# A change to a kernel

A Trainium2 kernel in raw Bass. Each change is traced through the code before it is run; then its result is given, and at the end why.

## The inputs

From the reference program:

~~~python
kernel_name = 'mk_adaln_d1_jaxref_r8_e0be88'
~~~

The reference program's inputs, by name, type and shape:

~~~text
L0_attn_x: float32 [2, 2048, 128]
L0_attn_W_in: float32 [128, 512]
L0_attn_conv_w: float32 [256, 1, 4]
L0_attn_conv_b: float32 [256]
L0_attn_W_xp: float32 [256, 40]
L0_attn_W_dt: float32 [8, 256]
L0_attn_dt_bias: float32 [256]
L0_attn_A_log: float32 [256, 16]
L0_attn_D_skip: float32 [256]
L0_attn_W_out: float32 [256, 128]
L0_ffn_Wq: float32 [128, 128]
L0_ffn_routers: float32 [255, 128]
L0_ffn_leaf_keys: float32 [256, 128]
L0_ffn_leaf_values: float32 [256, 128]
L0_ffn_Wout_w: float32 [128, 128]
L0_ffn_Wout_b: float32 [128]
L0_c: float32 [2, 128]
L0_wmod: float32 [128, 768]
~~~

## The kernel

This version passes the check below. Parts that the changes do not touch are left out, as marked.

~~~python
import math
import concourse.bass as bass
from concourse import mybir
from contextlib import ExitStack
def kernel_body(
    nc: bass.Bass,
    x: bass.AP,
    W_in: bass.AP,
    conv_w: bass.AP,
    conv_b: bass.AP,
    W_xp: bass.AP,
    W_dt: bass.AP,
    dt_bias: bass.AP,
    A_log: bass.AP,
    D_skip: bass.AP,
    W_out: bass.AP,
    Wq: bass.AP,
    routers: bass.AP,
    leaf_values: bass.AP,
    Wo: bass.AP,
    Wo_b: bass.AP,
    c: bass.AP,
    wmod: bass.AP,
    out: bass.AP,
):
    f32 = mybir.dt.float32
    bf16 = mybir.dt.bfloat16
    ALU = mybir.AluOpType
    ACT = mybir.ActivationFunctionType
    P = 128
    BATCH, L, DM = x.shape
    DI = W_out.shape[0]
    HALVES = DI // P
    R = W_dt.shape[0]
    N = (W_xp.shape[1] - R) // 2
    TAPS = conv_w.shape[2]
    HALO = TAPS - 1
    T = 512
    TILES = T // P
    CHUNKS = L // T
    GROUPS = BATCH * CHUNKS
    STEPS = N * HALVES
    K = GROUPS * STEPS
    NODES = routers.shape[0]
    LEAVES = leaf_values.shape[0]
    DEPTH = LEAVES.bit_length() - 1
    EPS = 1e-5
    THETA = 2.0 ** -5
    LOG_KNEE = math.log1p(THETA)
    GATE_MIN = 0.25
    QUARTERS = 4
    NQ = N // QUARTERS
    B_HI, C_ROW, B_MID, B_LO = 0, N, 64, 96
    PAIRS = K // HALVES
    RB, RY, RD, RP, RW = 3, HALVES, 6, 5, 2
    RM = {"f": 2, "t": 1}
    AHEAD_EXP, AHEAD_FILL, AHEAD_DBU, LAG_SUM = 5, 5, 2, 5
    N_STATS, N_XHAT = 5, 7
    F_SILU, F_ABS, F_SP, F_POLY, F_DELTA, F_DU = 10, (13, 15), (16, 17, 18, 20), (20, 21, 23), 24, (25, 26)
    F_HI, F_R1, F_MID, F_R2, F_LO = 18, 19, 21, 22, 24
    T_GATE, T_ADD, T_STATS, T_RSTD, T_XHAT = ((4, 5), (4, 5)), (14, 11), (15, 12), (16, 13), (18, 14)
    U_TANH, U_SIG, U_LEAF = (F_SILU, 0), (12, 1), ((13, 14, 15, 16, 17, 18), (2, 3, 4, 5, 6, 7))
    U_FIN = (28, 26)
    JOBS = {
        "f": {("xp", 0): (1, (0, 1), ()), ("xp", 1): (1, (2, 3), ()), ("z", 0): (1, (7,), ()),
              ("z", 1): (1, (8,), ()), ("dt", 0): (1, (11, 12), ()), ("dt", 1): (1, (13, 14), ()),
              ("xd", 0): (1, (15, 16), ()), ("tr", 0): (2, (28,), ())},
        "t": {("yt", 0): (-1, (6,), (6,)), ("yt", 1): (-1, (8,), (8,)), ("out", 0): (-1, (10, 11), (10,)),
              ("tr", 0): (-1, (19,), (15,)), ("pt", 0): (-2, (21,), (21,)), ("pt", 1): (-2, (23,), (23,)),
              ("ff", 0): (-2, (25, 26), (25,)), ("node", 0): (-1, (28,), (17,)),
              ("node", 1): (-1, (30,), (19,))},
    }
    BY_DVE = {"out", "ff"}
    WARM_START = 10
    WARM = {(-2, 28): 2, (-1, 10): 12, (-1, 18): 24}
    WARM.update({(GROUPS, s): 1 for s in range(6, 26)})
    WARM.update({(GROUPS, 12): 9, (GROUPS, 15): 4, (GROUPS, 17): 4, (GROUPS + 1, 20): 24})
    FIRST, LAST = -2, GROUPS + 1
    job_at, read_at, reads = {}, {"f": [], "t": []}, {}
    for side in JOBS:
        for g in range(FIRST, LAST + 1):
            for (name, part), (off, *steps) in sorted(JOBS[side].items(), key=lambda job: job[1][1 + (g >= GROUPS)]):
                if 0 <= g + off < GROUPS:
                    job_at[side, name, part, g + off] = len(read_at[side])
# ... lines 85 to 88 left out
    with ctx:
        def sb(name, shape, dt=f32):
            return ctx.enter_context(nc.sbuf_tensor(name, shape, dt))
        def sem(name):
            return ctx.enter_context(nc.semaphore(name))
        ident = sb("ident", [P, P])
        sel = sb("sel", [P, N, P], bf16)
        ones = sb("ones", [P, P])
        idle = sb("idle", [P, T], bf16)
        half_col = sb("half_col", [P, 1])
        neg_third_col = sb("neg_third_col", [P, 1])
        neg_log_knee = sb("neg_log_knee", [P, 1])
        w_in = sb("w_in", [P, 2 * DI])
        w_xp = sb("w_xp", [P, HALVES, P])
        w_dt = sb("w_dt", [R, DI])
        dtb = sb("dtb", [P, HALVES])
        w_xdt = sb("w_xdt", [P, HALVES, DI])
# ... lines 106 to 133 left out
        zu = sb("zu", [P, 2, 2 * HALVES, T])
        delta = sb("delta", [P, 2, HALVES, T])
        du = sb("du", [P, 2, HALVES, T])
        b_parts = sb("b_parts", [P, 2, T], bf16)
        f_bn = sb("f_bn", [P, TILES, 6])
        f_mv = sb("f_mv", [P, TILES, 2])
        f_ve = sb("f_ve", [P, TILES])
        f_rs = sb("f_rs", [P, TILES])
        f_xhat = sb("f_xhat", [P, TILES, DM])
        f_hT = sb("f_hT", [P, HALO + T])
        xd = sb("xd", [P, T])
        b_rest = sb("b_rest", [P, T])
        sp_abs = sb("sp_abs", [P, HALVES, T])
        sp_e = sb("sp_e", [P, HALVES, T])
        sp_t = sb("sp_t", [P, HALVES, T])
        sp_ln = sb("sp_ln", [P, HALVES, T])
        yg = sb("yg", [P, HALVES, T])
        ygT = sb("ygT", [P, HALVES, T])
# ... lines 152 to 165 left out
        w_dtin_t = t_xhat[0:R, 0:HALVES, :].rearrange("r h e -> r (h e)")
# ... lines 167 to 170 left out
        bb = [ctx.enter_context(nc.psum_tensor(f"bb{i}", [P, T], f32)) for i in range(RB)]
        yb = [ctx.enter_context(nc.psum_tensor(f"yb{i}", [P, T], f32)) for i in range(RY)]
        mb = {side: [ctx.enter_context(nc.psum_tensor(f"m{side}{i}", [P, T], f32)) for i in range(RM[side])]
              for side in RM}
        c_dram = nc.dram_tensor("c_dram", [GROUPS, N, T], f32, kind="Internal").ap()
# ... lines 176 to 181 left out
        s_const = sem("constants_made")
# ... lines 183 to 200 left out
        s_read = {("f", "act"): sem("f_product_read_by_act"), ("t", "act"): sem("t_product_read_by_act"),
                  ("t", "dve"): sem("t_product_read_by_dve")}
# ... lines 203 to 207 left out
        s_wdtt = sem("dt_weights_transposed")
        s_wdtc = sem("dt_weights_copied")
        s_wdtp = sem("dt_weights_multiplied")
        s_wdt = sem("dt_weights_ready")
        s_modc = sem("mod_columns_ready")
        s_fvar = sem("f_var_ready")
        s_frs = sem("f_rstd_ready")
        s_fxh = sem("f_xhat_ready")
        s_silu = sem("silu_done")
        s_hi = sem("b_hi_ready")
        s_r1 = sem("b_rest1_ready")
        s_mid = sem("b_mid_ready")
        s_r2 = sem("b_rest2_ready")
        s_lo = sem("b_parts_ready")
        s_poly = sem("softplus_series_ready")
# ... lines 223 to 235 left out
        block = ctx.enter_context(nc.Block())
        def job(side, name, part, g):
            n = job_at[side, name, part, g]
            return n, mb[side][n % RM[side]]
        def read_step(side, name, part, late):
            return JOBS[side][name, part][1 + late][-1] + 1
        def wait_job(eng, side, name, part, g):
            eng.wait_ge(s_job[side], job_at[side, name, part, g] + 1)
        def wait_read(eng, side, name, part, g):
            _, by, count = read_at[side][job_at[side, name, part, g]]
            eng.wait_ge(s_read[side, by], count)
        def wait_bank(eng, side, n):
            if n >= RM[side]:
                _, by, count = read_at[side][n - RM[side]]
                eng.wait_ge(s_read[side, by], count)
        def saves(pair):
            g, n = divmod(pair, N)
            return (g // CHUNKS) * (CHUNKS - 1) * N + (g % CHUNKS) * N + (n if saved(pair) else 0)
        def saved(pair):
            return pair // N % CHUNKS < CHUNKS - 1
        n_mod, n_conv, n_front, n_rest = 2, 3, 7, 9
        def leaf_products(eng, level, side):
            n = 1 << level
            child = prob[level % 2][:, :, 0:2 * n].rearrange("p i (n two) -> p i n two", two=2)
            node = go_r[:, :, n - 1:2 * n - 1]
            parent = prob[(level + 1) % 2][:, :, 0:n] if level else ones[:, 0:TILES].unsqueeze(2)
            if side:
                return eng.tensor_tensor(child[:, :, :, 1], parent, node, ALU.mult)
            return eng.tensor_tensor(child[:, :, :, 0], parent, child[:, :, :, 1], ALU.subtract)
        @block.sync
        def _(sp):
            count = {s_wmod: 0, s_wcv: 0, s_wfront: 0, s_w: 0}
            def load(dst, src, which=s_w):
                count[which] += 1
                sp.dma_start(dst, src, allow_slow_non_contiguous=True).then_inc(which, 16)
            def load_x(g):
                b, ch = divmod(g, CHUNKS)
                sp.dma_start(xs[:, g * TILES:(g + 1) * TILES, :],
                             x[b, ch * T:(ch + 1) * T, :].rearrange("(i p) d -> p i d", p=P)).then_inc(s_x if g else s_x0, 16)
            load_x(0)
            load(c_col[:, :], c.rearrange("b k -> k b"), s_wmod)
# ... lines 277 to 301 left out
            for g in range(-1, LAST + 1):
                f, u = g + 1, g - 2
                if f < GROUPS:
                    wait_read(sp, "f", "xd", 0, f)
                    sp.dma_start(c_dram[f, :, :], xd[C_ROW:C_ROW + N, :]).then_inc(s_cst, 16)
                    sp.wait_ge(s_cst, 16 * (f + 1))
                    for q in range(QUARTERS):
# ... lines 309 to 313 left out
                if u >= 0:
                    b, ch = divmod(u, CHUNKS)
                    wait_read(sp, "t", "ff", 0, u)
                    sp.dma_start(out[b, ch * T:(ch + 1) * T, :].rearrange("(i p) d -> p i d", p=P),
                                 xs[:, u * TILES:(u + 1) * TILES, :]).then_inc(s_out, 16)
            sp.wait_ge(s_out, 16 * GROUPS)
        @block.gpsimd
        def _(pool):
            seq = 0
            def chain(ins):
                nonlocal seq
                seq += 1
                ins.then_inc(s_pool, 1)
                pool.wait_ge(s_pool, seq)
            nc.gpsimd.memset(idle[:, :], 1.0).then_inc(s_idle, 1)
            nc.gpsimd.memset(w_xp[:, :, :], 0.0).then_inc(s_wz, 1)
            nc.gpsimd.memset(rout[:, 1, :], 0.0).then_inc(s_rt, 1)
            chain(nc.gpsimd.memset(ident[:, :], 0.0))
            chain(nc.gpsimd.affine_select(out=ident[:, :], in_=ident[:, :], compare_op=ALU.not_equal, fill=1.0,
# ... lines 333 to 336 left out
            chain(nc.gpsimd.memset(ones[:, :], 1.0))
            nc.gpsimd.memset(zeros[:, :], 0.0).then_inc(s_const, 1)
            chain(nc.gpsimd.memset(sel[:, :, :], 0.0))
            for first in (B_HI, B_MID, B_LO):
                chain(nc.gpsimd.affine_select(out=sel[:, :, :], in_=sel[:, :, :], compare_op=ALU.not_equal,
                                              fill=1.0, base=-first, pattern=[[-1, N], [0, P]],
                                              channel_multiplier=1))
            nc.gpsimd.memset(half_col[:, :], 0.5).then_inc(s_const, 1)
            for g in range(-1, LAST + 1):
                f, u, late = g + 1, g - 2, g >= GROUPS
                front, leaf = f < GROUPS, 0 <= u < GROUPS
                for s in range(STEPS):
                    if 0 <= g < GROUPS and s % HALVES == HALVES - 1:
                        n = s // HALVES
                        pair, q = g * N + n, n // NQ
                        if n % NQ == 0:
                            pool.wait_ge(s_cld[q], 16 * (g + 1))
                        pool.wait_ge(s_scan, HALVES * (pair + 1))
                        if saved(pair):
                            pool.wait_ge(s_save, saves(pair) + 1)
                        hp = h[:, pair % RP, :, :]
                        nc.gpsimd.tensor_tensor(hp, hp, c_rows[:, q, n % NQ, :].unsqueeze(1).broadcast_to([P, HALVES, T]),
                                                ALU.mult).then_inc(s_hc, 1)
                    if front and s == F_R1:
                        pool.wait_ge(s_hi, f + 1)
                        nc.gpsimd.tensor_tensor(b_rest[:, :], xd[:, :], b_parts[:, f % 2, :],
                                                ALU.subtract).then_inc(s_r1, 1)
                    if front and s == F_R2:
                        pool.wait_ge(s_r1, f + 1)
                        pool.wait_ge(s_mid, f + 1)
                        nc.gpsimd.tensor_tensor(b_rest[:, :], b_rest[:, :], b_parts[:, f % 2, :],
                                                ALU.subtract).then_inc(s_r2, 1)
                    if front and s in F_DU:
                        half = F_DU.index(s)
                        pool.wait_ge(s_delta, HALVES * f + half + 1)
                        pool.wait_ge(s_silu, f + 1)
                        nc.gpsimd.tensor_tensor(du[:, f % 2, half, :], delta[:, f % 2, half, :],
                                                zu[:, f % 2, HALVES + half, :], ALU.mult).then_inc(s_du, 1)
                    if leaf and u < GROUPS - 1 and s in U_LEAF[late]:
                        at = U_LEAF[late].index(s)
                        if at == 0:
                            pool.wait_ge(s_sig, u + 1)
                            for level in range(DEPTH - 4):
                                chain(leaf_products(nc.gpsimd, level, 1))
# ... lines 381 to 384 left out
                        elif at == 4:
                            if u:
                                wait_job(pool, "t", "pt", 1, u - 1)
                            chain(leaf_products(nc.gpsimd, DEPTH - 1, 1))
                        else:
                            leaf_products(nc.gpsimd, DEPTH - 1, 0).then_inc(s_prob, 1)
        @block.scalar
        def _(act):
            seq = 0
            def chain(ins):
                nonlocal seq
                seq += 1
                ins.then_inc(s_aseq, 1)
                act.wait_ge(s_aseq, seq)
            def rstd(var, out_, done, done_sem):
                act.wait_ge(var, done)
                chain(nc.scalar.activation(out_[0][:, :], out_[1][:, :], ACT.Ln))
                nc.scalar.activation(out_[0][:, :], out_[0][:, :], ACT.Exp, scale=-0.5).then_inc(done_sem, 1)
            act.wait_ge(s_wmod, 16 * n_mod)
            nc.scalar.activation(c_silu[:, :], c_col[:, :], ACT.Silu).then_inc(s_csilu, 1)
            nc.scalar.preload_act_table_set("natural_log_exp_and_others")
            def softplus_parts(f, at):
                if at == 0:
                    return nc.scalar.activation(sp_e[:, :, :], sp_abs[:, :, :], ACT.Exp, scale=-1.0), s_aseq
                act.wait_ge(s_aseq, seq)
                if at == 1:
                    return nc.scalar.activation(sp_t[:, :, :], sp_e[:, :, :], ACT.Square, scale=0.5,
                                                bias=neg_third_col[:, :]), s_poly
                if at == 2:
                    return nc.scalar.activation(sp_ln[:, :, :], sp_e[:, :, :], ACT.Ln, bias=ones[:, 0:1]), s_aseq
                return nc.scalar.activation(sp_ln[:, :, :], sp_ln[:, :, :], ACT.Relu,
                                            bias=neg_log_knee[:, :]), s_sp
            for g in range(FIRST, LAST + 1):
# ... lines 418 to 420 left out
                for s in range(STEPS):
# ... lines 422 to 428 left out
                        if ke >= RD:
                            act.wait_ge(s_scan, ke - RD + 1)
                        if ke == 0:
                            act.wait_ge(s_aneg, 1)
                        nc.scalar.activation(dA[:, ke % RD, :], delta[:, ge % 2, half, :], ACT.Exp,
                                             scale=a_neg[:, half, n:n + 1]).then_inc(s_dA, 1)
                    if g == -1 and s == 4:
                        act.wait_ge(s_wfront, 16 * n_front)
                        act.wait_ge(s_w, 16 * n_rest)
                        act.wait_ge(s_const, 1)
                        nc.scalar.activation(a_neg[:, :, :], alog[:, :, :], ACT.Exp).then_inc(s_aexp, 1)
                    if norm and s == N_STATS:
                        rstd(s_fvar, (f_rs, f_ve), m2 + 1, s_frs)
                    if norm and s == read_step("f", "tr", 0, False):
                        fb2 = m2 // CHUNKS
                        if m2:
                            wait_job(act, "f", "z", 1, m2 - 1)
                        else:
                            act.wait_ge(s_const, 1)
                        if m2 % CHUNKS:
                            nc.scalar.activation(f_hT[:, 0:HALO], f_hT[:, T:T + HALO], ACT.Copy).then_inc(s_halo, 1)
                        else:
                            nc.scalar.activation(f_hT[:, 0:HALO], zeros[:, :], ACT.Copy).then_inc(s_halo, 1)
                        wait_job(act, "f", "tr", 0, m2)
                        if m2 == 0:
# ... lines 454 to 456 left out
                        nc.scalar.activation(f_hT[:, HALO:HALO + T], job("f", "tr", 0, m2)[1][:, :], ACT.Identity,
                                             scale=mod_col[:, 1, fb2:fb2 + 1],
                                             bias=mod_col[:, 0, fb2:fb2 + 1]).then_inc(s_read["f", "act"], 1)
                    for half in range(HALVES):
                        if front and s == read_step("f", "xp", half, False):
                            wait_job(act, "f", "xp", half, f)
                            nc.scalar.activation(zu[:, f % 2, HALVES + half, :], job("f", "xp", half, f)[1][:, :],
                                                 ACT.Identity,
                                                 bias=cbias[:, half:half + 1]).then_inc(s_read["f", "act"], 1)
                        if front and s == read_step("f", "z", half, False):
                            wait_job(act, "f", "z", half, f)
                            if f >= 2:
                                act.wait_ge(s_gate, HALVES * (f - 2) + half + 1)
                            nc.scalar.activation(zu[:, f % 2, half, :], job("f", "z", half, f)[1][:, :],
                                                 ACT.Copy).then_inc(s_read["f", "act"], 1)
                    if front and s == F_SILU:
                        wait_read(act, "f", "z", 1, f)
                        nc.scalar.activation(zu[:, f % 2, :, :], zu[:, f % 2, :, :], ACT.Silu).then_inc(s_silu, 1)
                    if leaf and s == U_TANH[late]:
                        wait_read(act, "t", "node", 1, u)
                        nc.scalar.activation(go_r[:, :, :], go_r[:, :, :], ACT.Tanh, scale=0.5).then_inc(s_tanh, 1)
                    if s == (F_SILU if front else U_TANH[late]) and (front or leaf and u < GROUPS - 1):
                        nc.scalar.preload_act_table_set("natural_log_exp_and_others")
                    if tail and late and s == T_XHAT[late]:
                        nc.scalar.preload_act_table_set("silu_and_others")
                    if leaf and s == U_SIG[late]:
                        act.wait_ge(s_tanh, u + 1)
                        nc.scalar.activation(go_r[:, :, :], go_r[:, :, :], ACT.Identity, scale=0.5,
                                             bias=half_col[:, :]).then_inc(s_sig, 1)
                    if front and s == read_step("f", "xd", 0, False):
                        wait_job(act, "f", "xd", 0, f)
                        if f:
                            act.wait_ge(s_cst, 16 * f)
                            act.wait_ge(s_r1, f)
                        nc.scalar.activation(xd[:, :], job("f", "xd", 0, f)[1][:, :],
                                             ACT.Copy).then_inc(s_read["f", "act"], 1)
                    if front and s == F_HI:
                        wait_read(act, "f", "xd", 0, f)
                        nc.scalar.activation(b_parts[:, f % 2, :], xd[:, :], ACT.Copy).then_inc(s_hi, 1)
                    if front and s == F_MID:
                        act.wait_ge(s_r1, f + 1)
                        nc.scalar.activation(b_parts[B_MID:P, f % 2, :], b_rest[B_MID:P, :],
                                             ACT.Copy).then_inc(s_mid, 1)
                    if front and s == F_LO:
                        act.wait_ge(s_r2, f + 1)
                        nc.scalar.activation(b_parts[B_LO:P, f % 2, :], b_rest[B_LO:P, :],
                                             ACT.Copy).then_inc(s_lo, 1)
                    if front and s in F_ABS:
                        half = F_ABS.index(s)
                        wait_job(act, "f", "dt", half, f)
                        bank = job("f", "dt", half, f)[1]
                        if f:
                            act.wait_ge(s_delta, HALVES * f)
                        nc.scalar.activation(delta[:, f % 2, half, :], bank[:, :], ACT.Relu,
                                             bias=dtb[:, half:half + 1])
                        nc.scalar.activation(sp_abs[:, half, :], bank[:, :], ACT.Abs,
                                             bias=dtb[:, half:half + 1]).then_inc(s_read["f", "act"], 1)
                    if front and s in F_SP:
                        at = F_SP.index(s)
# ... lines 516 to 522 left out
                    for half in range(HALVES):
                        if tail and s == read_step("t", "yt", half, late):
                            wait_job(act, "t", "yt", half, t)
                            nc.scalar.activation(ygT[:, half, :], job("t", "yt", half, t)[1][:, :],
                                                 ACT.Copy).then_inc(s_read["t", "act"], 1)
                    if tail and s == read_step("t", "tr", 0, late):
                        wait_job(act, "t", "tr", 0, t)
                        nc.scalar.activation(t_hT[:, :], job("t", "tr", 0, t)[1][:, :], ACT.Identity,
                                             scale=mod_col[:, 4, tb:tb + 1],
                                             bias=mod_col[:, 3, tb:tb + 1]).then_inc(s_read["t", "act"], 1)
                    for part in range(2):
                        if leaf and s == read_step("t", "pt", part, late):
# ... lines 535 to 537 left out
                            nc.scalar.activation(probT[:, part, :], job("t", "pt", part, u)[1][:, :],
                                                 ACT.Copy).then_inc(s_read["t", "act"], 1)
                        if tail and s == read_step("t", "node", part, late):
                            wait_job(act, "t", "node", part, t)
                            if t:
                                act.wait_ge(s_prob, t)
                            nc.scalar.activation(go_r[:, 2 * part:2 * part + 2, :],
                                                 job("t", "node", part, t)[1][:, :].rearrange(
                                                     "p (i n) -> p i n", n=LEAVES),
                                                 ACT.Copy).then_inc(s_read["t", "act"], 1)
        @block.tensor
        def _(pe):
            def transpose(dst, src):
                return nc.tensor.transpose(dst, src, ident[:, :])
            def keep_warm(count):
                for _ in range(count):
                    nc.tensor.matmul(bb[RB - 1][:, :], idle[:, 0:P], idle[:, :], start=True, stop=True)
            pe.wait_ge(s_idle, 1)
            keep_warm(WARM_START)
            pe.wait_ge(s_const, 1)
            pe.wait_ge(s_wmod, 16 * n_mod)
            pe.wait_ge(s_csilu, 1)
            for m in range(6):
                last = nc.tensor.matmul(yb[0][:, m * BATCH:(m + 1) * BATCH], w_mod[:, m, :], c_silu[:, :],
                                        start=True, stop=True)
            last.then_inc(s_pre_pe, 1)
            def gate_and_dt_products():
                pe.wait_ge(s_cwide, 1)
                for b in range(BATCH):
                    for i, m in enumerate((2, 5)):
                        last = nc.tensor.matmul(yb[1][:, (2 * b + i) * DM:(2 * b + i + 1) * DM], c_wide[:, b, :],
                                                w_mod[:, m, :], start=True, stop=True)
                last.then_inc(s_pre_pe, 1)
                pe.wait_ge(s_wfront, 16 * n_front)
                for hh in range(HALVES):
                    last = nc.tensor.transpose(bb[0][0:R, hh * P:(hh + 1) * P], w_dtin[:, hh, :], ident[:, :])
                last.then_inc(s_wdtt, 1)
                pe.wait_ge(s_wdtc, 1)
                for hh in range(HALVES):
                    last = nc.tensor.matmul(bb[1][:, hh * DI:(hh + 1) * DI], w_dtin_t[:, hh * P:(hh + 1) * P],
                                            w_dt[:, :], start=True, stop=True)
                last.then_inc(s_wdtp, 1)
            def weight_transposes():
                pe.wait_ge(s_w, 16 * n_rest)
                pe.wait_ge(s_wdt, 1)
                for i in range(2):
                    transpose(bb[0][:, i * P:(i + 1) * P], rout[:, i, :])
                    transpose(bb[1][:, i * P:(i + 1) * P], leafv[:, i, :])
                transpose(bb[2][:, 0:P], wo).then_inc(s_pre_pe, 1)
            def weight_products():
                pe.wait_ge(s_pre_cp, 1)
                nc.tensor.matmul(mb["t"][0][:, 0:2 * P], wq[:, :], rout_t[:, :], start=True, stop=True)
                for i in range(2):
                    last = nc.tensor.matmul(mb["t"][0][:, (2 + i) * DM:(3 + i) * DM],
                                            leafv_t[:, i * P:(i + 1) * P], wo_t[:, :], start=True, stop=True)
                last.then_inc(s_pre_pe, 1)
            def product(g, side, name, part, piece, pieces):
# ... lines 595 to 617 left out
                elif name == "xd":
                    if piece == 0:
                        pe.wait_ge(s_silu, g + 1)
                    last = nc.tensor.matmul(bank[:, :], w_xp[:, piece, :], zu[:, g % 2, HALVES + piece, :],
                                            start=piece == 0, stop=piece == HALVES - 1)
                elif name == "dt":
                    if piece == 0:
                        pe.wait_ge(s_silu, g + 1)
                        if g == 0:
                            pe.wait_ge(s_wdt, 1)
# ... lines 628 to 659 left out
                else:
                    if piece == 0:
                        wait_read(pe, "t", "pt", 1, g)
                    for i in tiles:
                        dst = bank[:, i * P:(i + 1) * P]
                        nc.tensor.matmul(dst, ones[0:1, :], wo_b_g[0:1, b, :], start=True, stop=False)
                        for hh in range(2):
                            last = nc.tensor.matmul(dst, probT[:, hh, i * P:(i + 1) * P], leaf_out_g[:, b, hh, :],
                                                    start=False, stop=hh == 1)
                if piece == pieces - 1:
                    last.then_inc(s_job[side], 1)
            for g in range(FIRST, LAST + 1):
                for s in range(STEPS):
                    k = g * STEPS + s
                    kf, ks = k + AHEAD_FILL, k - LAG_SUM
                    if 0 <= kf < K and kf % HALVES == 0:
                        pair = kf // HALVES
                        gf, n = divmod(pair, N)
                        if n == 0:
# ... lines 679 to 683 left out
                        nc.tensor.matmul(bb[pair % RB][:, :], sel[:, n, :], b_parts[:, gf % 2, :],
                                         start=True, stop=True).then_inc(s_fill, 1)
                    if 0 <= ks < K:
                        gs, ss = divmod(ks, STEPS)
# ... lines 688 to 703 left out
                        last.then_inc(s_sum, 1)
                    for side in JOBS:
                        for (name, part), (off, *by_phase) in JOBS[side].items():
                            steps = by_phase[g >= GROUPS]
                            if s in steps and 0 <= g + off < GROUPS:
                                product(g + off, side, name, part, steps.index(s), len(steps))
                    if g == -1 and s == 8:
                        gate_and_dt_products()
                    if g == -1 and s == 9:
                        weight_transposes()
                    if g == -1 and s == 10:
                        weight_products()
                    if (g, s) in WARM:
                        if g >= GROUPS:
                            pe.wait_ge(s_dbu, PAIRS)
                        keep_warm(WARM[g, s])
        @block.vector
        def _(dve):
            seq = 0
            def chain(ins):
                nonlocal seq
                seq += 1
                ins.then_inc(s_dseq, 1)
                dve.wait_ge(s_dseq, seq)
            v = nc.vector
            def stats(g, bn, mv, ve, ready):
                for i in range(TILES):
                    last = v.bn_stats(bn[:, i, :], xs[:, g * TILES + i, :])
                chain(last)
                for i in range(TILES):
                    last = v.bn_aggr(mv[:, i, :], bn[:, i, :])
                chain(last)
                v.tensor_scalar(ve[:, :], mv[:, :, 1], EPS, None, ALU.add).then_inc(ready, 1)
            def normalise(g, mv, rs, rs_ready, xhat, ready):
                dve.wait_ge(rs_ready, g + 1)
                for i in range(TILES):
                    last = v.tensor_scalar(xhat[:, i, :], xs[:, g * TILES + i, :], mv[:, i, 0:1], rs[:, i:i + 1],
                                           ALU.subtract, ALU.mult)
                last.then_inc(ready, 1)
            def front_weights():
                dve.wait_ge(s_csilu, 1)
                dve.wait_ge(s_const, 1)
                for b in range(BATCH):
                    last = v.tensor_scalar(c_wide[:, b, :], ones[:, :], c_silu[:, b:b + 1], None, ALU.mult)
                last.then_inc(s_cwide, 1)
                dve.wait_ge(s_pre_pe, 1)
                chain(v.tensor_copy(mod_col[:, :, :], yb[0][:, 0:6 * BATCH].rearrange("p (m b) -> p m b", b=BATCH)))
                v.tensor_scalar(mod_col[:, 1, :], mod_col[:, 1, :], 1.0, None, ALU.add)
                v.tensor_scalar(mod_col[:, 4, :], mod_col[:, 4, :], 1.0, None, ALU.add).then_inc(s_modc, 1)
                dve.wait_ge(s_wcv, 16 * n_conv)
                for tap in range(TAPS):
                    last = v.tensor_tensor(w_conv[:, tap, :], w_in[:, 0:DI], taps[:, :, tap], ALU.mult)
                last.then_inc(s_wconv, 1)
            def dt_weights():
                dve.wait_ge(s_wdtt, 1)
                v.tensor_copy(w_dtin_t[:, :], bb[0][0:R, 0:DI]).then_inc(s_wdtc, 1)
                dve.wait_ge(s_wdtp, 1)
                v.tensor_copy(w_xdt[:, :, :],
                              bb[1][:, 0:HALVES * DI].rearrange("p (h e) -> p h e", h=HALVES)).then_inc(s_wdt, 1)
            def gates():
                dve.wait_ge(s_pre_pe, 2)
                chain(v.tensor_copy(gate_raw[:, :, :, :],
                                    yb[1][:, :].rearrange("p (b i d) -> p b i d", b=BATCH, i=2)))
                v.tensor_scalar(gate_sgn[:, :, :, :], gate_raw[:, :, :, :], 0.0, 2.0, ALU.is_ge, ALU.mult)
                chain(v.scalar_tensor_tensor(gate_abs[:, :, :, :], gate_raw[:, :, :, :], -1.0,
                                             gate_raw[:, :, :, :], ALU.mult, ALU.max))
                chain(v.tensor_scalar(gate_abs[:, :, :, :], gate_abs[:, :, :, :], GATE_MIN, None, ALU.max))
                chain(v.scalar_tensor_tensor(gate_raw[:, :, :, :], gate_sgn[:, :, :, :], -1.0,
                                             gate_abs[:, :, :, :], ALU.add, ALU.mult))
            def scan_weights():
                dve.wait_ge(s_w, 16 * n_rest)
                for hh in range(HALVES):
                    v.tensor_scalar(diag_d[:, hh, :], ident[:, :], dskip[:, hh:hh + 1], None, ALU.mult)
                dve.wait_ge(s_aexp, 1)
                v.tensor_scalar(a_neg[:, :, :], a_neg[:, :, :], -1.0, None, ALU.mult).then_inc(s_aneg, 1)
                dve.wait_ge(s_pre_pe, 3)
                v.tensor_copy(rout_t[:, :], bb[0][:, 0:2 * P])
                v.tensor_copy(wo_t[:, :], bb[2][:, 0:P])
                v.tensor_copy(leafv_t[:, :], bb[1][:, 0:2 * P]).then_inc(s_pre_cp, 1)
            def tail_weights():
                dve.wait_ge(s_pre_pe, 4)
                v.tensor_copy(w_node[:, :], mb["t"][0][:, 0:2 * P])
                chain(v.tensor_copy(leaf_out[:, :, :],
                                    mb["t"][0][:, 2 * DM:4 * DM].rearrange("p (i d) -> p i d", d=DM)))
                for b in range(BATCH):
                    for i in range(2):
                        v.tensor_tensor(w_out_g[:, b, i, :], w_out[:, i, :], gate_raw[:, b, 0, :], ALU.mult)
                        v.tensor_tensor(leaf_out_g[:, b, i, :], leaf_out[:, i, :], gate_raw[:, b, 1, :], ALU.mult)
                    last = v.tensor_tensor(wo_b_g[0:1, b, :], wo_b[0:1, :], gate_raw[0:1, b, 1, :], ALU.mult)
                last.then_inc(s_wready, 1)
            for g in range(FIRST, LAST + 1):
                m2, f, t, u, late = g + 2, g + 1, g - 1, g - 2, g >= GROUPS
                norm, front, tail, leaf = m2 < GROUPS, 0 <= f < GROUPS, 0 <= t < GROUPS, 0 <= u < GROUPS
                for s in range(STEPS):
                    if g == FIRST and s == N_XHAT + 1:
                        front_weights()
                    if g == -1 and s == 8:
                        dt_weights()
                        gates()
                    if g == -1 and s == 9:
                        scan_weights()
                    if g == -1 and s == 10:
                        tail_weights()
                    k = g * STEPS + s
                    if 0 <= k < K:
                        n, half = divmod(s, HALVES)
                        pair = k // HALVES
                        dve.wait_ge(s_dA, k + 1)
# ... lines 812 to 836 left out
                    if norm and s == N_STATS:
                        if m2 == 0:
                            dve.wait_ge(s_x0, 16)
                        else:
                            dve.wait_ge(s_x, 16 * (GROUPS - 1))
                        stats(m2, f_bn, f_mv, f_ve, s_fvar)
                    if norm and s == N_XHAT:
# ... lines 844 to 862 left out
                    if front and s == F_DELTA:
                        dve.wait_ge(s_dseq, poly_seq)
                        for half in range(HALVES):
                            v.tensor_tensor(delta[:, f % 2, half, :], delta[:, f % 2, half, :], sp_ln[:, half, :],
                                            ALU.subtract).then_inc(s_delta, 1)
                    if tail and s in T_GATE[late]:
                        half = T_GATE[late].index(s)
                        hg = HALVES * t + half
                        dve.wait_ge(s_sum, t * STEPS + STEPS - HALVES + half + 1)
                        if t:
                            wait_job(dve, "t", "yt", half, t - 1)
                        v.tensor_tensor(yg[:, half, :], yb[hg % RY][:, :], zu[:, t % 2, half, :],
                                        ALU.mult).then_inc(s_gate, 1)
                    if tail and s == T_ADD[late]:
                        wait_job(dve, "t", "out", 0, t)
                        x1 = xs[:, t * TILES:(t + 1) * TILES, :]
                        v.tensor_tensor(x1, job("t", "out", 0, t)[1][:, :].rearrange("p (i d) -> p i d", d=DM), x1,
                                        ALU.add).then_inc(s_read["t", "dve"], 1)
                    if tail and s == T_STATS[late]:
                        wait_read(dve, "t", "out", 0, t)
# ... lines 883 to 896 left out
                    if leaf and s == U_FIN[late]:
                        wait_job(dve, "t", "ff", 0, u)
                        x1 = xs[:, u * TILES:(u + 1) * TILES, :]
                        v.tensor_tensor(x1, job("t", "ff", 0, u)[1][:, :].rearrange("p (i d) -> p i d", d=DM), x1,
                                        ALU.add).then_inc(s_read["t", "dve"], 1)
_INS = ["L0_attn_x", "L0_attn_W_in", "L0_attn_conv_w", "L0_attn_conv_b", "L0_attn_W_xp", "L0_attn_W_dt",
        "L0_attn_dt_bias", "L0_attn_A_log", "L0_attn_D_skip", "L0_attn_W_out", "L0_ffn_Wq", "L0_ffn_routers",
        "L0_ffn_leaf_values", "L0_ffn_Wout_w", "L0_ffn_Wout_b", "L0_c", "L0_wmod"]
_OUTS = [((2, 2048, 128), "float32")]
def kernel(**inputs):
# ... lines 907 to 912 left out
    for name in _INS:
        a = _np.ascontiguousarray(inputs[name])
        arrays[f"in_{name}_dram"] = a
        args.append(nc.dram_tensor(f"in_{name}_dram", a.shape, _mybir.dt.from_np(a.dtype), kind="ExternalInput").ap())
    for i, (shape, dtype) in enumerate(_OUTS):
        dt = _mybir.dt.from_np(_np.dtype(dtype))
        args.append(nc.dram_tensor(f"out_{i}_dram", shape, dt, kind="ExternalOutput").ap())
# ... lines 920 to 924 left out
~~~

## The check

Each version is built for the chip and then run in the instruction-level simulator with its race detector on. The run must end, and the outputs must be finite and agree with the reference within bounds. A version can fail by a data race, a semaphore race, a deadlock, NaN or inf, wrong values, a read of memory that it has not written, or a refusal by the build. The simulator fills memory that was never written with NaN and refuses most reads of bytes that still belong to an earlier tile. The race detector takes semaphore waits and drains, with what follows from them, as order. Queue order serves between TensorE's matmuls and transposes, except in the row-tile case below; on another engine it does not order a compute instruction's write after an earlier compute instruction's read, whatever the distance. It also counts as data races, when nothing orders them, two engines on one PSUM bank and 32-partition quadrant, reads included; two matmuls from different row tiles of one tiling mode into one bank and quadrant; and two Pool instructions in which different Q7 cores both read or both write the same 16 partitions, the cores being counted from each operand's start partition. A wait on an engine's compute instruction covers its earlier compute instructions. Most reads of SBUF or PSUM bytes last written under another tensor's name are refused, padding included.

## Change 1, to the kernel above

~~~diff
--- before.py
+++ after.py
@@ -56,8 +56,9 @@
     RM = {"f": 2, "t": 1}
     AHEAD_EXP, AHEAD_FILL, AHEAD_DBU, LAG_SUM = 5, 5, 2, 5
     N_STATS, N_XHAT = 5, 7
+    F_SILU_0 = 4
     F_SILU, F_ABS, F_SP, F_POLY, F_DELTA, F_DU = 10, (13, 15), (16, 17, 18, 20), (20, 21, 23), 24, (25, 26)
-    F_HI, F_R1, F_MID, F_R2, F_LO = 18, 19, 21, 22, 24
+    F_HI, F_R1, F_MID, F_R2, F_LO = 18, 19, 20, 21, 22
     T_GATE, T_ADD, T_STATS, T_RSTD, T_XHAT = ((4, 5), (4, 5)), (14, 11), (15, 12), (16, 13), (18, 14)
     U_TANH, U_SIG, U_LEAF = (F_SILU, 0), (12, 1), ((13, 14, 15, 16, 17, 18), (2, 3, 4, 5, 6, 7))
     U_FIN = (28, 26)
@@ -95,6 +96,7 @@
         sel = sb("sel", [P, N, P], bf16)
         ones = sb("ones", [P, P])
         idle = sb("idle", [P, T], bf16)
+        neg_ident = sb("neg_ident", [P, P], bf16)
         half_col = sb("half_col", [P, 1])
         neg_third_col = sb("neg_third_col", [P, 1])
         neg_log_knee = sb("neg_log_knee", [P, 1])
@@ -142,7 +144,6 @@
         f_xhat = sb("f_xhat", [P, TILES, DM])
         f_hT = sb("f_hT", [P, HALO + T])
         xd = sb("xd", [P, T])
-        b_rest = sb("b_rest", [P, T])
         sp_abs = sb("sp_abs", [P, HALVES, T])
         sp_e = sb("sp_e", [P, HALVES, T])
         sp_t = sb("sp_t", [P, HALVES, T])
@@ -213,7 +214,8 @@
         s_fvar = sem("f_var_ready")
         s_frs = sem("f_rstd_ready")
         s_fxh = sem("f_xhat_ready")
-        s_silu = sem("silu_done")
+        s_silu = sem("u_silu_done")
+        s_zsilu = sem("z_silu_done")
         s_hi = sem("b_hi_ready")
         s_r1 = sem("b_rest1_ready")
         s_mid = sem("b_mid_ready")
@@ -341,7 +343,9 @@
                 chain(nc.gpsimd.affine_select(out=sel[:, :, :], in_=sel[:, :, :], compare_op=ALU.not_equal,
                                               fill=1.0, base=-first, pattern=[[-1, N], [0, P]],
                                               channel_multiplier=1))
-            nc.gpsimd.memset(half_col[:, :], 0.5).then_inc(s_const, 1)
+            chain(nc.gpsimd.memset(neg_ident[:, :], 0.0))
+            nc.gpsimd.affine_select(out=neg_ident[:, :], in_=neg_ident[:, :], compare_op=ALU.not_equal, fill=-1.0,
+                                    base=0, pattern=[[-1, P]], channel_multiplier=1).then_inc(s_const, 1)
             for g in range(-1, LAST + 1):
                 f, u, late = g + 1, g - 2, g >= GROUPS
                 front, leaf = f < GROUPS, 0 <= u < GROUPS
@@ -357,15 +361,6 @@
                         hp = h[:, pair % RP, :, :]
                         nc.gpsimd.tensor_tensor(hp, hp, c_rows[:, q, n % NQ, :].unsqueeze(1).broadcast_to([P, HALVES, T]),
                                                 ALU.mult).then_inc(s_hc, 1)
-                    if front and s == F_R1:
-                        pool.wait_ge(s_hi, f + 1)
-                        nc.gpsimd.tensor_tensor(b_rest[:, :], xd[:, :], b_parts[:, f % 2, :],
-                                                ALU.subtract).then_inc(s_r1, 1)
-                    if front and s == F_R2:
-                        pool.wait_ge(s_r1, f + 1)
-                        pool.wait_ge(s_mid, f + 1)
-                        nc.gpsimd.tensor_tensor(b_rest[:, :], b_rest[:, :], b_parts[:, f % 2, :],
-                                                ALU.subtract).then_inc(s_r2, 1)
                     if front and s in F_DU:
                         half = F_DU.index(s)
                         pool.wait_ge(s_delta, HALVES * f + half + 1)
@@ -432,11 +427,13 @@
                             act.wait_ge(s_aneg, 1)
                         nc.scalar.activation(dA[:, ke % RD, :], delta[:, ge % 2, half, :], ACT.Exp,
                                              scale=a_neg[:, half, n:n + 1]).then_inc(s_dA, 1)
-                    if g == -1 and s == 4:
+                    if g == -1 and s == 11:
                         act.wait_ge(s_wfront, 16 * n_front)
                         act.wait_ge(s_w, 16 * n_rest)
                         act.wait_ge(s_const, 1)
                         nc.scalar.activation(a_neg[:, :, :], alog[:, :, :], ACT.Exp).then_inc(s_aexp, 1)
+                    if g == -1 and s == 0:
+                        nc.scalar.preload_act_table_set("silu_and_others")
                     if norm and s == N_STATS:
                         rstd(s_fvar, (f_rs, f_ve), m2 + 1, s_frs)
                     if norm and s == read_step("f", "tr", 0, False):
@@ -469,13 +466,18 @@
                                 act.wait_ge(s_gate, HALVES * (f - 2) + half + 1)
                             nc.scalar.activation(zu[:, f % 2, half, :], job("f", "z", half, f)[1][:, :],
                                                  ACT.Copy).then_inc(s_read["f", "act"], 1)
-                    if front and s == F_SILU:
-                        wait_read(act, "f", "z", 1, f)
-                        nc.scalar.activation(zu[:, f % 2, :, :], zu[:, f % 2, :, :], ACT.Silu).then_inc(s_silu, 1)
+                    if front and s == (F_SILU if f else F_SILU_0):
+                        wait_read(act, "f", "xp", 1, f)
+                        u_part = zu[:, f % 2, HALVES:, :]
+                        nc.scalar.activation(u_part, u_part, ACT.Silu).then_inc(s_silu, 1)
+                        for fz in ((), (0, 1))[f] if f < 2 else (f,):
+                            wait_read(act, "f", "z", 1, fz)
+                            z_part = zu[:, fz % 2, 0:HALVES, :]
+                            nc.scalar.activation(z_part, z_part, ACT.Silu).then_inc(s_zsilu, 1)
                     if leaf and s == U_TANH[late]:
                         wait_read(act, "t", "node", 1, u)
                         nc.scalar.activation(go_r[:, :, :], go_r[:, :, :], ACT.Tanh, scale=0.5).then_inc(s_tanh, 1)
-                    if s == (F_SILU if front else U_TANH[late]) and (front or leaf and u < GROUPS - 1):
+                    if s == (U_TANH[late] if not front else F_SILU if f else F_SILU_0) and (front or leaf and u < GROUPS - 1):
                         nc.scalar.preload_act_table_set("natural_log_exp_and_others")
                     if tail and late and s == T_XHAT[late]:
                         nc.scalar.preload_act_table_set("silu_and_others")
@@ -487,19 +489,17 @@
                         wait_job(act, "f", "xd", 0, f)
                         if f:
                             act.wait_ge(s_cst, 16 * f)
-                            act.wait_ge(s_r1, f)
-                        nc.scalar.activation(xd[:, :], job("f", "xd", 0, f)[1][:, :],
-                                             ACT.Copy).then_inc(s_read["f", "act"], 1)
+                        xd_bank = job("f", "xd", 0, f)[1]
+                        nc.scalar.activation(xd[:, :], xd_bank[:, :], ACT.Copy).then_inc(s_read["f", "act"], 1)
                     if front and s == F_HI:
-                        wait_read(act, "f", "xd", 0, f)
-                        nc.scalar.activation(b_parts[:, f % 2, :], xd[:, :], ACT.Copy).then_inc(s_hi, 1)
+                        nc.scalar.activation(b_parts[:, f % 2, :], xd_bank[:, :], ACT.Copy).then_inc(s_hi, 1)
                     if front and s == F_MID:
                         act.wait_ge(s_r1, f + 1)
-                        nc.scalar.activation(b_parts[B_MID:P, f % 2, :], b_rest[B_MID:P, :],
+                        nc.scalar.activation(b_parts[B_MID:P, f % 2, :], xd_bank[B_MID:P, :],
                                              ACT.Copy).then_inc(s_mid, 1)
                     if front and s == F_LO:
                         act.wait_ge(s_r2, f + 1)
-                        nc.scalar.activation(b_parts[B_LO:P, f % 2, :], b_rest[B_LO:P, :],
+                        nc.scalar.activation(b_parts[B_LO:P, f % 2, :], xd_bank[B_LO:P, :],
                                              ACT.Copy).then_inc(s_lo, 1)
                     if front and s in F_ABS:
                         half = F_ABS.index(s)
@@ -561,17 +561,19 @@
                 last = nc.tensor.matmul(yb[0][:, m * BATCH:(m + 1) * BATCH], w_mod[:, m, :], c_silu[:, :],
                                         start=True, stop=True)
             last.then_inc(s_pre_pe, 1)
-            def gate_and_dt_products():
+            def gate_products():
                 pe.wait_ge(s_cwide, 1)
                 for b in range(BATCH):
                     for i, m in enumerate((2, 5)):
                         last = nc.tensor.matmul(yb[1][:, (2 * b + i) * DM:(2 * b + i + 1) * DM], c_wide[:, b, :],
                                                 w_mod[:, m, :], start=True, stop=True)
                 last.then_inc(s_pre_pe, 1)
+            def dt_weight_transposes():
                 pe.wait_ge(s_wfront, 16 * n_front)
                 for hh in range(HALVES):
                     last = nc.tensor.transpose(bb[0][0:R, hh * P:(hh + 1) * P], w_dtin[:, hh, :], ident[:, :])
                 last.then_inc(s_wdtt, 1)
+            def dt_weight_products():
                 pe.wait_ge(s_wdtc, 1)
                 for hh in range(HALVES):
                     last = nc.tensor.matmul(bb[1][:, hh * DI:(hh + 1) * DI], w_dtin_t[:, hh * P:(hh + 1) * P],
@@ -669,6 +671,8 @@
                 if piece == pieces - 1:
                     last.then_inc(s_job[side], 1)
             for g in range(FIRST, LAST + 1):
+                f = g + 1
+                front = 0 <= f < GROUPS
                 for s in range(STEPS):
                     k = g * STEPS + s
                     kf, ks = k + AHEAD_FILL, k - LAG_SUM
@@ -707,11 +711,24 @@
                             steps = by_phase[g >= GROUPS]
                             if s in steps and 0 <= g + off < GROUPS:
                                 product(g + off, side, name, part, steps.index(s), len(steps))
-                    if g == -1 and s == 8:
-                        gate_and_dt_products()
-                    if g == -1 and s == 9:
+                    if front and s in (F_R1, F_R2):
+                        if s == F_R1:
+                            pe.wait_ge(s_const, 2)
+                            wait_read(pe, "f", "xd", 0, f)
+                            pe.wait_ge(s_hi, f + 1)
+                        else:
+                            pe.wait_ge(s_mid, f + 1)
+                        nc.tensor.matmul(job("f", "xd", 0, f)[1][:, :], neg_ident[:, :], b_parts[:, f % 2, :],
+                                         start=False, stop=True,
+                                         skip_group_check=True).then_inc(s_r1 if s == F_R1 else s_r2, 1)
+                    if g == FIRST and s == 29:
+                        dt_weight_transposes()
+                    if g == -1 and s == 1:
+                        dt_weight_products()
+                    if g == -1 and s == 10:
+                        gate_products()
                         weight_transposes()
-                    if g == -1 and s == 10:
+                    if g == -1 and s == 17:
                         weight_products()
                     if (g, s) in WARM:
                         if g >= GROUPS:
@@ -750,13 +767,12 @@
                 chain(v.tensor_copy(mod_col[:, :, :], yb[0][:, 0:6 * BATCH].rearrange("p (m b) -> p m b", b=BATCH)))
                 v.tensor_scalar(mod_col[:, 1, :], mod_col[:, 1, :], 1.0, None, ALU.add)
                 v.tensor_scalar(mod_col[:, 4, :], mod_col[:, 4, :], 1.0, None, ALU.add).then_inc(s_modc, 1)
+                dve.wait_ge(s_wdtt, 1)
+                v.tensor_copy(w_dtin_t[:, :], bb[0][0:R, 0:DI]).then_inc(s_wdtc, 1)
                 dve.wait_ge(s_wcv, 16 * n_conv)
                 for tap in range(TAPS):
                     last = v.tensor_tensor(w_conv[:, tap, :], w_in[:, 0:DI], taps[:, :, tap], ALU.mult)
                 last.then_inc(s_wconv, 1)
-            def dt_weights():
-                dve.wait_ge(s_wdtt, 1)
-                v.tensor_copy(w_dtin_t[:, :], bb[0][0:R, 0:DI]).then_inc(s_wdtc, 1)
                 dve.wait_ge(s_wdtp, 1)
                 v.tensor_copy(w_xdt[:, :, :],
                               bb[1][:, 0:HALVES * DI].rearrange("p (h e) -> p h e", h=HALVES)).then_inc(s_wdt, 1)
@@ -797,12 +813,10 @@
                 for s in range(STEPS):
                     if g == FIRST and s == N_XHAT + 1:
                         front_weights()
-                    if g == -1 and s == 8:
-                        dt_weights()
+                    if g == -1 and s == 10:
                         gates()
-                    if g == -1 and s == 9:
                         scan_weights()
-                    if g == -1 and s == 10:
+                    if g == -1 and s == F_DELTA + 1:
                         tail_weights()
                     k = g * STEPS + s
                     if 0 <= k < K:
@@ -869,6 +883,7 @@
                         half = T_GATE[late].index(s)
                         hg = HALVES * t + half
                         dve.wait_ge(s_sum, t * STEPS + STEPS - HALVES + half + 1)
+                        dve.wait_ge(s_zsilu, t + 1)
                         if t:
                             wait_job(dve, "t", "yt", half, t - 1)
                         v.tensor_tensor(yg[:, half, :], yb[hg % RY][:, :], zu[:, t % 2, half, :],
~~~

### Trace

1. Hunks in order.
- Constants: new `F_SILU_0 = 4`; `F_MID, F_R2, F_LO` become 20, 21, 22.
- `neg_ident` [128,128] bf16 added, `b_rest` removed, `s_zsilu` added.
- Pool: the last `half_col` memset is replaced by building `neg_ident`, which carries the second `s_const` increment. The two `b_rest` subtractions go, with their waits on `s_hi`, `s_r1`, `s_mid`.
- ACT: the `a_neg` Exp moves from (g,s) = (-1,4) to (-1,11); a table preload at (-1,0); Silu is split into a u part (`s_silu`) and a z part (`s_zsilu`); HI, MID and LO copies read `xd_bank` in PSUM.
- PE: `gate_and_dt_products` is split in three; new accumulating matmuls into the xd bank increment `s_r1`, `s_r2`; set-up calls move to (-2,29), (-1,1), (-1,10), (-1,17). Banks `bb[0..2]`, `yb[1]`, `mb`.
- DVE: the dt copies go into `front_weights`; `gates` and `scan_weights` at (-1,10); `tail_weights` at (-1,25); the gate waits on `s_zsilu`.

2. Sizes. BATCH 2, L 2048, T 512: GROUPS = 8. RB = 3, so `keep_warm` writes `bb[RB - 1]` = `bb[2]`, all 512 columns, all 128 partitions. SBUF changes by +256 − 2048 bytes per partition; PSUM tensors are unchanged.

3. Who writes `half_col` now? The printed memset is gone, and `half_col` is still the bias at `U_SIG`. Lines 333 to 336 of the Pool prologue are left out, and no printed line writes `neg_third_col` or `neg_log_knee` either. Whether `half_col` has another writer cannot be decided from the printed lines. Its first read is at g = 2 (u = 0).

4. Do the moved set-up waits form a cycle?
- DVE (-2,7) normalises group 0, then (-2,8) `front_weights`: `s_pre_pe` ≥ 1, `s_modc`, wait `s_wdtt` ≥ 1.
- PE (-2,28) runs job tr 0, whose input comes from DVE (-2,7), before the block. PE (-2,29) waits on `s_wfront` (DMA) and increments `s_wdtt`.
- DVE copies `bb[0]`, increments `s_wdtc`, then `s_wconv`, then waits `s_wdtp`.
- PE (-1,0) and (-1,1) run xp 0; the waits of that branch of `product` are left out, but `s_wconv` and `s_modc` are both incremented before DVE blocks. Then `dt_weight_products` waits `s_wdtc` ≥ 1, already met, and increments `s_wdtp`.
- DVE (-1,10): `gates` needs `s_pre_pe` ≥ 2 (PE (-1,10)); `scan_weights` needs `s_aexp` (ACT (-1,11)). ACT before that needs DVE stats at (-1,5) and PE z jobs at steps 7, 8, all earlier.
- PE (-1,17) waits `s_pre_cp`, which DVE gives at (-1,10).
The printed waits close without a cycle. `s_pre_pe` order stays 1 mod, 2 gates, 3 transposes, 4 products.

5. `bb[0]` and `bb[1]` in the set-up. `weight_transposes` rewrites both after `pe.wait_ge(s_wdt, 1)`, the DVE copy out of `bb[1]`, which also covers the earlier DVE copy out of `bb[0]`. Ordered.

6. `bb[2]` at (-1,10). PE stream in that step, in code order:
- `gate_products()`
- `weight_transposes()`, ending in `transpose(bb[2][:, 0:P], wo).then_inc(s_pre_pe, 1)` (value 3)
- `if (g, s) in WARM:` with `WARM[(-1, 10)] = 12`, which the diff leaves alone. The only wait there is under `if g >= GROUPS`, false for g = -1. Twelve matmuls write `bb[2][:, :]` with `start=True`.

The reader is DVE `scan_weights`: `dve.wait_ge(s_pre_pe, 3)`, then `v.tensor_copy(wo_t[:, :], bb[2][:, 0:P])`, and `s_pre_cp` is incremented by the copy after it.

Question: does PE wait for that copy before the warm matmuls? Before the change, the transposes were at step 9 and step 10 ran `weight_products()`, whose first line is `pe.wait_ge(s_pre_cp, 1)`, ahead of `keep_warm(12)`. That wait now sits at (-1,17). Between the `wo` transpose and the first warm matmul PE has no wait at all.

Does DVE wait for the warm matmuls? They carry no increment. Value 3 of `s_pre_pe` is on the transpose, which precedes them. `s_aexp` comes from ACT (-1,11), whose latest printed PE waits are the z jobs of steps 7 and 8. No edge exists in either direction.

So a TensorE write and a VectorE read meet on `bb[2]`, columns 0 to 127, every quadrant, unordered. The Trainium skill, "PSUM — Partial Sum Buffer", states that two engines on one bank and quadrant collide and must be semaphore-guarded. In value terms the warm product (ones against ones, 128.0) can replace the transposed `wo` before the copy. This pair is a data race on every schedule.

7. The other warm entries. (-2,28) precedes the `wo` transpose on the TensorE queue. (-1,18) follows the `s_pre_cp` wait at (-1,17), so it is safe.

8. The xd bank. Front jobs: tr 0 is n = 0; at g = -1, xp 1, 2; z 3, 4; dt 5, 6; xd 7; tr 8. xd for f is n = 8f + 7, always `mb["f"][1]` (7, 39, 63 for f = 0, 4, 7).
- ACT step 17 waits the job and copies to `xd`; step 18 reads the same bank under that earlier wait and increments `s_hi`.
- PE 19 waits `s_const` ≥ 2 (`neg_ident` written), the xd read and `s_hi` ≥ f+1. ACT 20 waits `s_r1`; PE 21 waits `s_mid`; ACT 22 waits `s_r2`. The engines alternate strictly.
- `start=False` adds, because the xd group wrote the whole bank and no printed `start=True` lands there in between; the same skill page allows a synchronised read in mid-group. Rows 64 up get rest − mid; rows below 64 are subtracted twice but not read again.
- Next writer: xp 0 of f+1 (n+2). `wait_bank` names only the step 17 read, not the LO copy at 22. xp consumes `f_hT`, written by ACT at step 29 after LO; the wait for it is in the left-out part of `product`, so this stays undecided.
- How the builder treats `skip_group_check=True`, the Trainium skill does not say.

9. Removed `act.wait_ge(s_r1, f)`. It guarded Pool's read of `xd`, which is gone. The remaining reader is the DMA, covered by `act.wait_ge(s_cst, 16 * f)`.

10. Split Silu. f = 0: u part at step 4, after `wait_read` of xp 1 (read step 3+1 = 4, earlier in the code). f = 1 at (0,10): z of 0 and 1, `s_zsilu` = 2. f ≥ 2: one each, count f+1, ending at 8. The gate for t = 0 at (1,4) needs 1; t = 7 needs 8. The z part of slot 0 is rewritten for f = 2 only after `s_gate`. Counts agree.

11. `mb["t"][0]`: written at (-1,17), read at DVE (-1,25) under `s_pre_pe` ≥ 4; the first tail job is at (1,6).

12. Weighing. Step 6 is certain, rests on printed lines only, and falls at (-1,10), ahead of the xd bank reuse of step 8 and the `half_col` question of step 3. No cycle blocks the run before it. A refusal of the new matmul at build would come earlier, but nothing printed supports one. The forecast is a data race on `bb[2]` between `keep_warm` and the `wo_t` copy.

Verdict before the run: it fails with a data race (chance of passing: 3 in 100).

### Result

The version failed with a data race.

~~~text
PsumBankConflict: PSUM bank conflict (core 0): DVE READ(bb2) and the earlier PE WRITE(bb2) both use PSUM bank 2, partitions 0-31, and nothing orders them: the earlier instruction is PE instruction #63 and engine DVE is only synchronized with PE instructions through #51.
Prior Instruction I-2077 :  PE Matmult out=[dt.float32@bb2_set:[[512, 128], [1, 512]]] in=[dt.bfloat16@idle_set:[[512, 128], [1, 512]], dt.bfloat16@idle_set:[[512, 128], [1, 128]]] start_tensor_calc=True stop_tensor_calc=True tile_size=(128, 128) tile_position=(0, 0) 
Current Instruction I-4729 : DVE TensorCopy out=[dt.float32@wo_t_set:[[128, 128], [1, 128]]] in=[dt.float32@bb2_set:[[512, 128], [1, 128]]] 
~~~

## Trying a fix

Step 6 found this: DVE's `wo_t` copy reads `bb2` with PE ordered only through #51, and #63 is twelve later, matching `WARM[(-1, 10)] = 12`. A repair must put the `wo` transpose or `s_pre_cp` between them; key (-1, 9) does so without a new wait.

~~~diff
--- before.py
+++ after.py
@@ -74,5 +74,5 @@
     BY_DVE = {"out", "ff"}
     WARM_START = 10
-    WARM = {(-2, 28): 2, (-1, 10): 12, (-1, 18): 24}
+    WARM = {(-2, 28): 2, (-1, 9): 12, (-1, 18): 24}
     WARM.update({(GROUPS, s): 1 for s in range(6, 26)})
     WARM.update({(GROUPS, 12): 9, (GROUPS, 15): 4, (GROUPS, 17): 4, (GROUPS + 1, 20): 24})
~~~

At (-1, 9) the twelve writes precede the `wo` transpose on the TensorE queue, so `s_pre_pe` at 3 covers them; the next warm group, at (-1, 18), follows the `s_pre_cp` wait. No earlier printed reader of `bb[2]` exists, and no count or space changes. Faults that the first stop hid may show: `half_col` without a writer, or the xd bank's reuse. Both rest on left-out lines, so passing is likely but not sure. Chance of passing: 77 in 100.

The patched version passed the check.

The passing run confirms step 6: with the twelve matmuls ahead of the `wo` transpose, `bb[2]` draws no report; it was not run on a chip. The patch cures the fault and keeps all twelve, giving up only their place after the gate products and the transposes. Key (-1, 17), behind `weight_products()` and its `s_pre_cp` wait, would also serve. "must put" is too strong: a bank without a pending reader would do.

## Why change 1 failed

The rule is in the check and in the Trainium skill, "PSUM — Partial Sum Buffer": two engines must not use one bank and quadrant without a semaphore between them. Before the change, the `s_pre_cp` wait in `weight_products()` protected these lines, ahead of the warm matmuls in the same step.

A chip would be harmed (not run): overlap raises the collision error, and warm matmuls landing first leave 128.0 where `wo` transposed belongs.

The trace in hindsight. Step 6 decided it, with the right pair, bank and lost wait.

Three doubts rested on left-out lines or unknown builder behaviour and were marked so. The patched version differs from the failing one only in `WARM`, so it keeps all three places. Step 3: `half_col` drew no fault, so it likely has a writer in the left-out Pool lines. Step 8: the reuse of `mb["f"][1]` by xp 0 after the LO copy drew no race report, likely through a wait in the left-out part of `product`. Steps 8 and 12: the build accepts `skip_group_check=True`. Step 4 leaned on left-out xp waits, and the run shows no cycle. These passes speak for the simulator, not the chip.

To carry over. When set-up calls move to other steps, list the waits that travel with them and find the unchanged instructions that stood behind those waits. Warm-up matmuls count as writers of their PSUM bank and must be ordered, before or after, against every read or write of another engine in the quadrants of it that they write.
